# A change to a kernel

A Trainium2 kernel in raw Bass. Each change is traced through the code before it is run; then its result is given, and at the end why.

## The inputs

From the reference program:

~~~python
kernel_name = 'mk_prb_d2_jaxref_r8_49ae02'
~~~

The reference program's inputs, by name, type and shape:

~~~text
L0_attn_x: float32 [32, 256, 128]
L0_attn_W_qkv: float32 [128, 384]
L0_attn_b_qkv: float32 [384]
L0_attn_W_out: float32 [128, 128]
L0_attn_b_out: float32 [128]
L0_attn_rel_emb_k: float32 [129, 8]
L0_attn_rel_emb_v: float32 [129, 8]
L0_ffn_Wg: float32 [16, 128]
L0_ffn_We_gate: float32 [16, 64, 128]
L0_ffn_We_up: float32 [16, 64, 128]
L0_ffn_We_down: float32 [16, 128, 64]
L0_ffn_Ws_gate: float32 [256, 128]
L0_ffn_Ws_up: float32 [256, 128]
L0_ffn_Ws_down: float32 [128, 256]
L0_ffn_Wsg: float32 [1, 128]
L1_attn_q_w: float32 [128, 128]
L1_attn_k_w: float32 [128, 128]
L1_attn_v_w: float32 [128, 128]
L1_attn_o_w: float32 [128, 128]
L1_ffn_router_w: float32 [16, 128]
L1_ffn_router_b: float32 [16]
L1_ffn_w1: float32 [16, 128, 512]
L1_ffn_b1: float32 [16, 512]
L1_ffn_w2: float32 [16, 512, 128]
L1_ffn_b2: float32 [16, 128]
~~~

## The kernel

This version passes the check below. Parts that the changes do not touch are left out, as marked.

~~~python
import math
from contextlib import ExitStack
import numpy as np
import concourse.bass as bass
from concourse import mybir
from concourse.alu_op_type import AluOpType as ALU
F32 = mybir.dt.float32
BF16 = mybir.dt.bfloat16
F32R = mybir.dt.float32r
I32 = mybir.dt.int32
U32 = mybir.dt.uint32
ACT = mybir.ActivationFunctionType
AX = mybir.AxisListType
P = 128
S = 256
D = 128
H = 16
C = 8
R = 64
KT = S // P
E = 16
HID = 64
SH = 256
NK = E * HID // P + SH // P
FF = 512
EPS = 1e-5
MAGIC = 0x5F3759DF
NCHUNK = E * HID // P
NG = E + 1
# ... lines 30 to 36 stand in the diff
SLOPES = np.asarray([(2.0 ** (-8.0 / H)) ** (i + 1) for i in range(H)], np.float32)
def program(nc, io, nb, cap):
    T = nb * S
    NT = T // P
    SLOTS = E * cap
    JT = cap // P
    ctx = ExitStack()
    with ctx:
        def sb(name, shape, dt=F32):
            return ctx.enter_context(nc.sbuf_tensor(name, shape, dt))
        def sem(name):
            return ctx.enter_context(nc.semaphore(name))
        packed = nc.dram_tensor("packed", (SLOTS + 2 * T, D), F32).ap()
        expert_out = nc.dram_tensor("expert_out", (SLOTS, D), F32).ap()
        xnT0 = nc.dram_tensor("xnT0", (nb, P, S), F32).ap()
        xnT1 = nc.dram_tensor("xnT1", (nb, P, S), F32).ap()
        NU = 2 * S - 1
        rel_v_ext = nc.dram_tensor("rel_v_ext", (NU, C), F32).ap()
        gate_rows = nc.dram_tensor("gate_rows", (E + 1, 512), F32).ap()
# ... lines 56 to 63 left out
        wview, at = {}, 0
        for name, n in WEIGHTS.items():
            wview[name] = weights[:, at:at + n]
# ... lines 67 to 71 left out
        ident = cview["ident"]
# ... lines 73 to 81 left out
        with ExitStack() as pa:
            def sa(name, shape, dt=F32):
                return pa.enter_context(nc.sbuf_tensor(name, shape, dt))
            def bank_a(name):
                return pa.enter_context(nc.psum_tensor(name, [P, 512], F32))
            def sema(name):
                return pa.enter_context(nc.semaphore(name + "_f"))
# ... lines 89 to 93 left out
            U_ps = [bank_a(f"up{i}") for i in range(2)]
# ... lines 95 to 138 left out
            stored = [sema(f"xnT_stored{i}") for i in range(2)]
# ... lines 140 to 160 left out
            block = pa.enter_context(nc.Block())
            @block.sync
            def _(sp):
                def load_x(p):
                    if p >= 2:
                        sp.wait_ge(x_in[p % 2], 16 * (p // 2))
                    sp.dma_start(residual[:, TP * p:TP * p + TP, :],
                                 io["x"][W * p:W * (p + 1), :].rearrange("(n p) d -> p n d", p=P)).then_inc(x_in[p % 2], 16)
                load_x(0)
                sp.dma_start(consts[:, :], io["consts"]).then_inc(consts_in, 16)
                sp.dma_start(weights[:, :], io["weights"]).then_inc(weights_in, 16)
                load_x(1)
                sp.dma_start(ffn_in[:, :], io["ffn_in"]).then_inc(ffn_loaded, 16)
                sp.dma_start(rows[:, :], io["rows"].partition_broadcast(P)).then_inc(rows_in, 16)
                ek, ev = io["rel_k"], io["rel_v"]
                lo, n = S - 1 - R, 2 * R + 1
                sp.dma_start(rel_v_ext[lo:lo + n, :], ev).then_inc(ext_sem, 16)
                sp.dma_start(rel_v_ext[0:lo, :], ev[0:1, :].to_broadcast((lo, C))).then_inc(ext_sem, 16)
                sp.dma_start(rel_v_ext[lo + n:NU, :], ev[n - 1:n, :].to_broadcast((lo, C))).then_inc(ext_sem, 16)
                sp.dma_start(tri_f[:, :], io["tri"]).then_inc(tri_in, 16)
                for half in range(2):
                    sp.dma_start(rel_k[half * D // 2:(half + 1) * D // 2, :],
                                 bass.AP(tensor=ek.tensor, offset=0, ap=[[0, H // 2], [n, C], [1, n]])).then_inc(rel_k_in, 16)
                def broadcast_gates(p):
# ... lines 185 to 192 left out
                    for half in range(2):
                        sp.dma_start(to[each * half:each * half + each, 0:NCHUNK, :],
                                     bass.AP(tensor=gate_rows.tensor, offset=W * half, ap=[[0, each], [2 * W, NCHUNK], [1, W]])
                                     ).then_inc(gate_in[p % 2], 16)
                    sp.dma_start(to[:, NCHUNK, :], bass.AP(tensor=gate_rows.tensor, offset=W * E, ap=[[0, P], [1, W]])
                                 ).then_inc(gate_in[p % 2], 16)
                nz = 2 * NK * P
                for p in range(NP):
# ... lines 201 to 203 left out
                    sp.dma_start(xnT0[2 * p:2 * p + 2].rearrange("b p s -> p b s"),
                                 xnT[p % 2][:, :].rearrange("p (b s) -> p b s", b=2)).then_inc(stored[p % 2], 16)
                    broadcast_gates(p)
                    if p == 0:
                        sp.wait_ge(ext_sem, 48)
                        sp.dma_start(rel_v[:, :], bass.AP(tensor=rel_v_ext.tensor, offset=0, ap=[[C, P], [1, (S + P) * C]])).then_inc(rel_v_in, 16)
# ... lines 210 to 216 left out
                for i in range(2):
                    sp.wait_ge(stored[i], 16 * (NP // 2))
# ... lines 219 to 221 left out
            def _(pool):
                pool.wait_ge(rows_in, 16)
                for c in range(FIRST, NK * NP):
# ... lines 225 to 232 left out
                    if new is not None:
                        pool.wait_ge(xn_done, new + 1)
                        here = residual[:, TP * new:TP * (new + 1), :]
                        pool.tensor_tensor(here, here, rview["bout"].unsqueeze(1).to_broadcast((P, TP, D)), ALU.add).then_inc(bout_added, 1)
                    new = front_pair(c, 9)
                    if new is not None:
# ... lines 239 to 241 left out
                        pool.tensor_tensor(xnT2[new % 3][:, 1, :].bitcast(F32R), xnT[new % 2][:, :], xnT2[new % 3][:, 0, :],
                                           ALU.subtract).then_inc(parts_done, 1)
# ... lines 244 to 247 left out
            def _(act):
                for c in range(FIRST, NK * NP):
# ... lines 250 to 256 left out
                    if new is not None:
                        act.wait_ge(turned, new + 1)
                        if new >= 2:
                            act.wait_ge(stored[new % 2], 16 * (new // 2))
                            act.wait_ge(parts_done, new - 1)
                        act.copy(xnT[new % 2][:, :], M_ps[:, :]).then_inc(xnT_moved, 1)
# ... lines 263 to 265 left out
                        act.copy(xnT2[new % 3][:, 0, :].bitcast(F32R), xnT[new % 2][:, :]).then_inc(upper_done, 1)
                        if new == 0:
                            act.wait_ge(ffn_loaded, 16)
                            act.copy(ffn2[:, 0, :].bitcast(F32R), ffn_in[:, :]).then_inc(split, 1)
# ... lines 270 to 275 left out
                    if new is not None:
# ... lines 277 to 279 left out
                        act.copy(gatesT[:, :], M_ps[0:NG, :]).then_inc(gatesT_moved, 1)
            @block.vector
            def _(dve):
# ... lines 283 to 331 left out
                def gate_values(p):
# ... lines 333 to 340 left out
                    dve.tensor_tensor(gates[:, :, 0:E], oh[:, :, 0, :], oh[:, :, 1, :], ALU.add).then_inc(gates_done, 1)
                def lower_parts():
                    dve.wait_ge(ffn_loaded, 16)
                    dve.wait_ge(split, 1)
                    dve.tensor_tensor(ffn2[:, 1, :].bitcast(F32R), ffn_in[:, :], ffn2[:, 0, :], ALU.subtract).then_inc(split, 1)
                def tables():
# ... lines 347 to 357 left out
                    dve.tensor_tensor(rel_tab[:, 1, 2 * R + 1:3 * R], far[0].to_broadcast((P, R - 1)),
                                      far[1].to_broadcast((P, R - 1)), ALU.subtract).then_inc(prepared, 1)
                def add_ffn(p):
# ... lines 361 to 363 left out
                    dve.tensor_tensor(here, here, D_ps[p % 2][:, :].rearrange("p (t d) -> p t d", d=D), ALU.add).then_inc(added, 1)
                for s in range(FIRST, NK * NP):
# ... lines 366 to 375 left out
                    if front_pair(s, 10) is not None:
                        dve.tensor_tensor(gap[:, :], m8[:, :, 1], m8[:, :, 0], ALU.subtract).then_inc(gap_done, 1)
# ... lines 378 to 383 left out
                    if p >= 0:
                        dve.wait_ge(u_full, s + 1)
                        dve.tensor_tensor(hid[p % 2][:, k, :], ga[s % 2][:, :], U_ps[s % 2][:, :], ALU.mult).then_inc(hid_raw, 1)
# ... lines 387 to 410 left out
            def _(pe):
# ... lines 412 to 438 left out
                def up(p, k):
# ... lines 440 to 452 left out
                def down(p, k):
# ... lines 454 to 472 left out
        with ExitStack() as pm:
            def sm(name, shape, dt=F32):
                return pm.enter_context(nc.sbuf_tensor(name, shape, dt))
            def bank_m(name, n=1):
                return pm.enter_context(nc.psum_tensor(name, [P, 512 * n], F32))
            def semm(name):
                return pm.enter_context(nc.semaphore(name + "_m"))
# ... lines 480 to 495 left out
            bias = [[sm(f"rel_bias{qt}_{i}", [P, 4, S]) for i in range(3)] for qt in range(2)]
# ... lines 497 to 663 left out
            def _(pool):
                for qt in range(2):
                    for i in range(3):
                        pool.memset(bias[qt][i][:, :, :], 0.0).then_inc(bias_zeroed, 1)
                for i in range(2):
                    pool.memset(v_of[i][:, :, :, :], 0.0).then_inc(zeros_set, 1)
                def rows_of(p):
# ... lines 671 to 673 left out
                    pool.tensor_tensor(scat_f[:, :, :], dumpk[:, :, :], sk[:, :, :], ALU.add).then_inc(rows_known, 1)
# ... lines 675 to 704 left out
            def _(act):
                def move(name, b):
                    if name == "q":
# ... lines 708 to 710 left out
                        act.copy(q_raw[:, :], M_ps[:, 0:S]).then_inc(spare_free, 1)
# ... lines 712 to 719 left out
                    if name == "xn2T":
# ... lines 721 to 723 left out
                        act.copy(xn2T[:, :], M_ps[:, :]).then_inc(spare_free, 1)
# ... lines 725 to 729 left out
                for s in STEPS:
# ... lines 731 to 737 left out
                    if 0 <= u < NUL:
# ... lines 739 to 742 left out
                        act.copy(probsT[:, u % UB // 4, u % 4, 0, :, :].rearrange("p j q -> p (j q)"), PT_ps[:, :]).then_inc(moved0, 1)
# ... lines 744 to 746 left out
                    if 0 <= u < NUL and width(u) == S:
                        act.wait_ge(turned, halves_turned(u) + 2)
                        act.copy(probsT[:, u % UB // 4, u % 4, 1, :, :].rearrange("p j q -> p (j q)"), PT_ps[:, :]).then_inc(moved1, 1)
# ... lines 750 to 757 left out
            def _(dve):
# ... lines 759 to 786 left out
                def top_two(p):
                    n = job_no["router1", p]
                    dve.wait_ge(spare_full, n)
                    dve.tensor_tensor(logit[:, :, :], M_ps[:, 0:TP * E].rearrange("p (t e) -> p t e", e=E),
                                      rview["brouter1"].unsqueeze(1).to_broadcast((P, TP, E)), ALU.add).then_inc(spare_free, 1)
# ... lines 792 to 795 left out
                    dve.tensor_tensor(gap[:, :], m8[:, :, 1], m8[:, :, 0], ALU.subtract).then_inc(gap_done, 1)
# ... lines 797 to 804 left out
                    dve.tensor_tensor(chosen[:, :, :], oh[:, :, 0, :], oh[:, :, 1, :], ALU.add).then_inc(chosen_done, 1)
# ... lines 806 to 810 left out
                def slots(p):
# ... lines 812 to 827 left out
                    dve.tensor_scalar(dump_at[:, :, :], dump_at[:, :, :], float(TP * P), None, ALU.add).then_inc(slots_done, 1)
                def slot_weights(p):
# ... lines 830 to 833 left out
                    link(dve.tensor_tensor(slot_w[:, TP * p:TP * (p + 1), :], gk2[:, :, :],
                                           den[:, :].unsqueeze(2).to_broadcast((P, TP, 2)), ALU.mult))
# ... lines 836 to 838 left out
                for s in STEPS:
                    if 0 <= s < NUL:
# ... lines 841 to 844 left out
                        elif s == NU0:
# ... lines 846 to 848 left out
                        for j in range(4):
                            dve.tensor_tensor_reduce(neg[s % 2][:, j, 0:w], S_ps[:, 512 * j:512 * j + w],
                                                     bias_of(s)[:, j, :] if s < NU0 else alibi[:, 4 * j + s % 4, S - w:S],
                                                     1.0, 3e38, ALU.add, ALU.min, low[s % 3][:, j:j + 1]).then_inc(lowest, 1)
# ... lines 853 to 859 left out
                    if s >= 9 and s % 4 == 1 and s // 4 - 2 < 2 * nb:
# ... lines 861 to 864 left out
                        dve.tensor_tensor(z[:, g % 2, :].rearrange("p (a q) -> p a q", q=4),
                                          RV_ps[:, :].rearrange("p (a q) -> p a q", q=4),
                                          cview["mask_rel"].unsqueeze(1).to_broadcast((P, P, 4)), ALU.mult).then_inc(rel_masked, 1)
                    b, r = divmod(s, UB)
                    if 1 <= b <= NB0:
# ... lines 870 to 872 left out
                        if r == 3:
# ... lines 874 to 877 left out
                            dve.tensor_copy(rinv_c[:, :, :, :].rearrange("p t h c -> p (t h) c"),
                                            rinv[:, :, :].rearrange("p t h -> p (t h)").unsqueeze(2).to_broadcast((P, 2 * H, C))
                                            ).then_inc(inverted, 1)
                    for name, b in jobs_at.get(s - 1, ()):
                        if name == "v":
# ... lines 883 to 887 left out
                            for kt in range(KT):
                                to = v_of[b % 2][:, kt, :, :]
                                heads = bass.AP(tensor=to.tensor, offset=to.offset, ap=[to.ap[0], [D + C, 4], [32, 4], [1, C]])
                                made = M_ps[:, kt * D:(kt + 1) * D].rearrange("p (j i c) -> p i j c", i=4, c=C)
                                if b < nb:
                                    ins = dve.tensor_tensor(heads, made, rview["bv"].rearrange("p (j i c) -> p i j c", i=4, c=C), ALU.add)
# ... lines 894 to 896 left out
                        if name == "turn_b":
# ... lines 898 to 900 left out
                            if b < nb:
                                link(dve.tensor_tensor(ctx_all[:, :], M_ps[:, 0:S], ctx_s[:, :], ALU.add))
# ... lines 903 to 905 left out
                        if name == "out":
# ... lines 907 to 909 left out
                            dve.tensor_tensor(here, here, M_ps[:, 0:S].rearrange("p (a d) -> p a d", a=2), ALU.add).then_inc(spare_free, 1)
# ... lines 911 to 936 left out
            def _(pe):
                def project(name, b):
# ... lines 939 to 941 left out
                    if name == "q":
                        pe.wait_ge(xt_in[b % 2], 16 * (b // 2 + 1))
                        ins = pe.matmul(M_ps[:, 0:S], wview["wqkv"][:, 0:D] if b < nb else wview["q1"], xt[b % 2][:, :], start=True, stop=True)
                    if name == "k":
                        ins = pe.matmul(M_ps[:, 0:S], wview["wqkv"][:, D:2 * D] if b < nb else wview["k1"], xt[b % 2][:, :], start=True, stop=True)
                    if name == "v":
                        for i in range(KT):
                            ins = pe.matmul(M_ps[:, i * D:(i + 1) * D], xt[b % 2][:, i * P:(i + 1) * P],
                                            wview["wqkv"][:, 2 * D:3 * D] if b < nb else wview["v1"],
                                            start=True, stop=True)
                    if name in ("turn_a", "turn_b"):
                        if b < nb:
                            pe.wait_ge(rel_masked, 2 * b + 2)
                        if name == "turn_a" or b >= nb:
                            pe.wait_ge(inverted, b + 1)
                            for qt in range(2):
                                ins = pe.matmul(M_ps[:, S + qt * P:S + (qt + 1) * P], rinv_c[:, qt, :, :].rearrange("p h c -> p (h c)"), ident,
                                                start=True, stop=True)
                        where = z[:, :, :].rearrange("p t (g h q) -> p t g h q", g=8, q=4)
                        for t in () if b >= nb else range(0, 2) if name == "turn_a" else range(2, 4):
                            for i in range(4):
                                for j in range(4):
                                    rows = slice(32 * j, 32 * j + 32)
# ... lines 965 to 968 left out
                    if name == "out":
                        pe.wait_ge(spare_free, job_no["turn_b", b])
                        for i in range(2):
                            ins = pe.matmul(M_ps[:, i * D:(i + 1) * D], ctxT[:, i * P:(i + 1) * P], wview["wout"] if b < nb else wview["o1"], start=True, stop=True)
                    if name == "xn2T":
                        pe.wait_ge(xn2_done, b + 1)
                        for i in range(TP):
                            ins = pe.transpose(M_ps[:, i * P:(i + 1) * P], xn2[b % 2][:, i, :], ident)
                    if name == "router1":
                        pe.wait_ge(spare_free, job_no["xn2T", b])
                        for i in range(TP):
                            ins = pe.matmul(M_ps[:, i * E:(i + 1) * E], xn2T[:, i * P:(i + 1) * P], wview["wrouter1"], start=True, stop=True)
# ... lines 981 to 991 left out
                def score(u):
# ... lines 993 to 998 left out
                    for j in range(4):
                        rows = slice(32 * j, 32 * j + 32)
# ... lines 1001 to 1003 left out
                def relative(u):
# ... lines 1005 to 1007 left out
                    for j in range(4):
                        rows = slice(32 * j, 32 * j + 32)
# ... lines 1010 to 1012 left out
                def turn(u, kt):
                    if kt == 0:
                        pe.wait_ge(exped, 4 * (u + 1))
                        if u >= 1 and width(u - 1) == S:
                            pe.wait_ge(moved1, second_halves(u))
                        elif u >= 1:
                            pe.wait_ge(moved0, u)
                    else:
                        pe.wait_ge(moved0, u + 1)
                    for j in range(4):
                        ins = pe.transpose(PT_ps[:, j * P:(j + 1) * P], probs[u % 3][:, j, kt * P:(kt + 1) * P], ident)
                    ins.then_inc(turned, 1)
                def value(u):
# ... lines 1026 to 1035 left out
                    for kt in range(halves):
                        pt = probsT[:, qt, i, kt, :, :]
                        for j in range(4):
                            rows = slice(32 * j, 32 * j + 32)
# ... lines 1040 to 1058 left out
                for s in STEPS:
                    if 0 <= s - 2 < NUL:
                        turn(s - 2, 0)
# ... lines 1062 to 1065 left out
                    if 0 <= s - 2 < NUL and width(s - 2) == S:
                        turn(s - 2, 1)
                    u, ur = s + 1, s + LEAD
                    if 0 <= ur < NUL + LEAD - 1:
                        if 0 <= u - 1:
                            pe.wait_ge(lowest, 4 * u)
                        if ur >= 1:
                            pe.wait_ge(rel_moved, min(ur, NU0))
                        if 0 <= u:
                            ins = score(u)
                        if ur < NU0:
                            ins = relative(ur)
                        ins.then_inc(scored, 1)
                    for name, b in jobs_at.get(s, ()):
                        project(name, b)
        v_of = [sb(f"v1_heads{i}", [P, KT, 4, D]) for i in range(2)]
        zeros_set = sem("zeros_set")
        with ExitStack() as pc:
            def sc(name, shape, dt=F32):
                return pc.enter_context(nc.sbuf_tensor(name, shape, dt))
            def bank_c(name):
                return pc.enter_context(nc.psum_tensor(name, [P, 512], F32))
            T_ps = [bank_c(f"slotsT{i}") for i in range(2)]
# ... lines 1089 to 1199 stand in the diff
            def sbb(name, shape, dt=F32):
                return pb.enter_context(nc.sbuf_tensor(name, shape, dt))
            def bank_b(name):
                return pb.enter_context(nc.psum_tensor(name, [P, 512], F32))
            def semb(name):
                return pb.enter_context(nc.semaphore(name + "_b"))
            S_ps = [bank_b(f"scores1_{j}") for j in range(4)]
            PT_ps = [bank_b(f"probsT1_{k}") for k in range(KT)]
            O_ps = bank_b("values1")
            M_ps = bank_b("projected1")
            xt = [sbb(f"xt1_{i}", [P, S]) for i in range(2)]
            q_of = [sbb(f"q1_heads{i}", [P, 4, S]) for i in range(2)]
            q_raw = sbb("q1_raw", [P, S])
            kT = [sbb(f"kT1_{i}", [P, S]) for i in range(2)]
            neg = [sbb(f"neg_scores1_{i}", [P, 4, S]) for i in range(3)]
            low = [sbb(f"low1_{i}", [P, 4]) for i in range(3)]
            probs = [sbb(f"probs1_{i}", [P, 4, S]) for i in range(3)]
            probsT = [sbb(f"probsT1_s{i}", [P, KT, 4, P]) for i in range(3)]
# ... lines 1218 to 1270 left out
            job_no = {(name, b): n + 1 for n, (_, name, b) in enumerate(job_list)}
# ... lines 1272 to 1275 left out
            block = pb.enter_context(nc.Block())
            def store(sp, b):
                sp.wait_ge(spare_free, job_no["out", b])
                sp.dma_start(io["out"].rearrange("(b i p) d -> b p i d", i=2, p=P)[LATE + b],
                             total[b % 2][:, :, :]).then_inc(written[b % 2], 16)
            @block.sync
            def _(sp):
                for b in range(NB):
# ... lines 1284 to 1286 left out
                    if b >= 3:
                        store(sp, b - 3)
                    if b - 2 in FINISH:
                        e = FINISH.index(b - 2)
                        sp.wait_ge(done_steps, 3 * (e + 1))
                        sp.dma_start(io["out"].rearrange("(b i p) d -> b p i d", i=2, p=P)[e], done_two[:, :, :]).then_inc(done_written, 16)
                for b in range(NB - 3, NB):
                    store(sp, b)
# ... lines 1295 to 1298 left out
            def _(pool):
                def gather(b):
                    for i in range(2):
                        for k in range(2):
                            pool.indirect_dma_start(out=expert_rows[b % 2][:, i, k, :], out_offset=None, in_=expert_out,
                                                    in_offset=bass.IndirectOffsetOnAxis(ap=slot_ids[:, 2 * (LATE + b) + i, k:k + 1], axis=0)
# ... lines 1305 to 1310 left out
                def finish(e):
                    for i in range(2):
                        for k in range(2):
                            pool.indirect_dma_start(out=done_rows[:, i, k, :], out_offset=None, in_=expert_out,
                                                    in_offset=bass.IndirectOffsetOnAxis(ap=slot_ids[:, 2 * e + i, k:k + 1], axis=0)
                                                    ).then_inc(done_gathered, 16)
                    pool.wait_ge(done_gathered, 64 * (e + 1))
                    pool.tensor_tensor(done_weighted[:, :, :, :], done_rows[:, :, :, :],
                                       slot_w[:, 2 * e:2 * e + 2, :].unsqueeze(3).to_broadcast((P, 2, 2, D)), ALU.mult).then_inc(done_steps, 1)
                    pool.wait_ge(done_steps, 3 * e + 1)
                    pool.tensor_tensor(done_one[:, :, :], done_weighted[:, :, 0, :], residual[:, 2 * e:2 * e + 2, :],
                                       ALU.add).then_inc(done_steps, 1)
# ... lines 1323 to 1325 left out
                    pool.tensor_tensor(done_two[:, :, :], done_one[:, :, :], done_weighted[:, :, 1, :], ALU.add).then_inc(done_steps, 1)
                query_heads(0)
                gather(0)
                for b in range(NB):
# ... lines 1330 to 1336 left out
                    pool.tensor_tensor(weighted[:, :, :, :], expert_rows[b % 2][:, :, :, :],
                                       slot_w[:, 2 * (LATE + b):2 * (LATE + b) + 2, :].unsqueeze(3).to_broadcast((P, 2, 2, D)),
                                       ALU.mult).then_inc(rows_weighted, 1)
                    pool.wait_ge(rows_weighted, b + 1)
                    pool.tensor_tensor(with_one[:, :, :], weighted[:, :, 0, :], residual[:, 2 * (LATE + b):2 * (LATE + b) + 2, :],
                                       ALU.add).then_inc(one_added, 1)
# ... lines 1343 to 1347 left out
                    pool.tensor_tensor(with_two[b % 2][:, :, :], with_one[:, :, :], weighted[:, :, 1, :],
                                       ALU.add).then_inc(both_added, 1)
# ... lines 1350 to 1352 left out
            def _(act):
                def move(name, b):
                    n = job_no[name, b]
                    if name == "qk":
# ... lines 1357 to 1359 left out
                        act.copy(q_raw[:, :], M_ps[:, 0:S])
                        act.copy(kT[b % 2][:, :], M_ps[:, S:2 * S]).then_inc(spare_free, 1)
                    elif name == "v":
# ... lines 1363 to 1367 left out
                        for a in range(KT):
                            to = v_of[b % 2][:, a, :, :]
                            ins = act.copy(bass.AP(tensor=to.tensor, offset=to.offset, ap=[to.ap[0], [D + C, 4], [32, 4], [1, C]]),
                                           M_ps[:, a * D:(a + 1) * D].rearrange("p (j i c) -> p i j c", i=4, c=C))
                        ins.then_inc(spare_free, 1)
                for s in STEPS:
                    if 0 <= s < NU1:
# ... lines 1375 to 1380 left out
                        for j in range(2):
                            act.wait_ge(lowest, 4 * s + j + 1)
                            act.activation(probs[s % 3][:, j, 0:w], neg[s % 3][:, j, 0:w], ACT.Exp,
                                           bias=low[s % 3][:, j:j + 1], scale=-1.0,
                                           accum_out=sums[g % 2][:, j, i:i + 1]).then_inc(exped, 1)
                    u = s - 2
                    if 0 <= u < NU1 and half_of(u) == 1:
# ... lines 1388 to 1390 left out
                        act.copy(probsT[u % 3][:, 1, :, :].rearrange("p g q -> p (g q)"), PT_ps[1][:, :]).then_inc(moved1, 1)
                    if 0 <= s < NU1:
                        for j in range(2, 4):
                            act.wait_ge(lowest, 4 * s + j + 1)
                            act.activation(probs[s % 3][:, j, 0:w], neg[s % 3][:, j, 0:w], ACT.Exp,
                                           bias=low[s % 3][:, j:j + 1], scale=-1.0,
# ... lines 1397 to 1400 left out
            def _(dve):
                for s in STEPS:
# ... lines 1403 to 1411 left out
                    if 0 <= s < NU1:
# ... lines 1413 to 1418 left out
                        for j in range(4):
                            dve.tensor_tensor_reduce(neg[s % 3][:, j, 0:w], S_ps[j][:, 0:w],
                                                     alibi[:, 4 * j + i, S - w:S], 1.0, 3e38, ALU.add, ALU.min,
                                                     low[s % 3][:, j:j + 1]).then_inc(lowest, 1)
                    u = s - 2
                    if 0 <= u < NU1:
# ... lines 1425 to 1428 left out
                        if u % 4 == 3:
# ... lines 1430 to 1435 left out
                            dve.tensor_copy(rinv_c[:, :, :], rinv[:, :].unsqueeze(2).to_broadcast((P, H, C))).then_inc(inverted, 1)
                    for name, b in jobs_at.get(s - 1, ()):
                        if name == "out":
# ... lines 1439 to 1442 left out
                            dve.tensor_tensor(total[b % 2][:, :, :], M_ps[:, 0:S].rearrange("p (a d) -> p a d", a=2),
                                              with_two[b % 2][:, :, :], ALU.add).then_inc(spare_free, 1)
            @block.tensor
            def _(pe):
                def project(name, b):
# ... lines 1448 to 1450 left out
                    if name == "qk":
                        pe.wait_ge(xt_in[b % 2], 16 * (b // 2 + 1))
                        pe.matmul(M_ps[:, 0:S], wview["q1"], xt[b % 2][:, :], start=True, stop=True)
                        ins = pe.matmul(M_ps[:, S:2 * S], wview["k1"], xt[b % 2][:, :], start=True, stop=True)
                    elif name == "v":
                        for i in range(KT):
                            ins = pe.matmul(M_ps[:, i * D:(i + 1) * D], xt[b % 2][:, i * P:(i + 1) * P], wview["v1"],
                                            start=True, stop=True)
                    elif name == "out":
                        pe.wait_ge(normed, 2 * b + 2)
                        for i in range(2):
                            ins = pe.matmul(M_ps[:, i * D:(i + 1) * D], ctxT[b % 2][:, i * P:(i + 1) * P], wview["o1"],
                                            start=True, stop=True)
                    ins.then_inc(spare_full, 1)
                def score(u):
# ... lines 1466 to 1471 left out
                    for j in range(4):
                        rows = slice(32 * j, 32 * j + 32)
# ... lines 1474 to 1476 left out
                def turn(u):
                    pe.wait_ge(exped, 4 * (u + 1))
                    for kt in range(half_of(u) + 1):
                        if kt == 0 and u >= 1:
                            pe.wait_ge(moved0, u)
                        if kt == 1 and wide_before(u):
                            pe.wait_ge(moved1, wide_before(u))
                        for j in range(4):
                            ins = pe.transpose(PT_ps[kt][:, j * P:(j + 1) * P], probs[u % 3][:, j, kt * P:(kt + 1) * P], ident)
                        ins.then_inc(turned, 1)
                def value(u):
# ... lines 1488 to 1496 left out
                    for kt in range(n):
                        for j in range(4):
                            rows = slice(32 * j, 32 * j + 32)
                            ins = pe.matmul(O_ps[rows, 0:P], v_of[b % 2][:, kt, i, rows], probsT[u % 3][:, kt, j, :],
                                            start=(i == 0 and kt == 0), stop=(i == 3 and kt == n - 1), skip_group_check=True)
                    if i == 3:
                        pe.wait_ge(inverted, g + 1)
                        ins = pe.matmul(O_ps[:, P:2 * P], rinv_c[:, :, :].rearrange("p h c -> p (h c)"), ident, start=True, stop=True)
                    ins.then_inc(valued, 1)
                for s in STEPS:
                    if 0 <= s - 2 < NU1:
                        turn(s - 2)
# ... lines 1509 to 1514 left out
def shape_constants(nb, cap):
    T = nb * S
    p = np.arange(P)
    back = p[:, None] + P - np.arange(S)[None, :]
    turn = np.zeros((P, 4, 4, 32))
    for t in range(4):
        for i in range(4):
            for ch in range(C):
                turn[32 * t + np.arange(4) * C + ch, t, i, C * i + ch] = 1
    c = {
        "ident": np.eye(P),
        "iota": np.broadcast_to(np.arange(E), (P, E)),
        "dump": (E * cap + p[:, None, None] + P * np.arange(4)[None, :, None] + T * np.arange(2)[None, None, :]).reshape(P, 8),
# ... lines 1528 to 1530 left out
        "pick_head": turn.reshape(P, -1),
# ... lines 1532 to 1535 left out
    return {n: v.astype(np.float32) for n, v in named.items()}
def capacity(tokens):
    return max(1, int(math.ceil(1.25 * tokens * 2 / E)))
def kernel(**inputs):
    import concourse.bacc as bacc
    from concourse.bass_utils import run_bass_kernel_spmd
    a = {k: np.asarray(v) for k, v in inputs.items()}
    nb = a["L0_attn_x"].shape[0]
    T = nb * S
    cap = capacity(T)
    wqkv, bqkv = a["L0_attn_W_qkv"], a["L0_attn_b_qkv"]
    w = {
        "wqkv": wqkv,
        "wout": a["L0_attn_W_out"],
        "wdown": np.concatenate([a["L0_ffn_We_down"].transpose(0, 2, 1).reshape(E * HID, D), a["L0_ffn_Ws_down"].T],
                                axis=0).reshape(NK, P, D).transpose(1, 0, 2).reshape(P, NK * D),
        "wrouter0": np.concatenate([a["L0_ffn_Wg"], a["L0_ffn_Wsg"]], axis=0).T,
        "bq": bqkv[0:D].reshape(P, 1),
        "bk": bqkv[D:2 * D].reshape(P, 1),
# ... lines 1555 to 1560 stand in the diff
        "weights": np.concatenate([w[n] for n in WEIGHTS], axis=1),
        "ffn_in": np.concatenate([a["L0_ffn_We_gate"].reshape(E * HID, D), a["L0_ffn_Ws_gate"],
                                  a["L0_ffn_We_up"].reshape(E * HID, D), a["L0_ffn_Ws_up"]], axis=0).T,
# ... lines 1564 to 1570 stand in the diff
    nc = bacc.Bacc("TRN2", target_bir_lowering=False, num_devices=1)
    io = {k[3:]: nc.dram_tensor(k, v.shape, mybir.dt.from_np(v.dtype), kind="ExternalInput").ap() for k, v in arrays.items()}
    io["out"] = nc.dram_tensor("out_0", (T, D), F32, kind="ExternalOutput").ap()
    program(nc, io, nb, cap)
    r = run_bass_kernel_spmd(nc, [arrays], core_ids=[0])
    return r.results[0]["out_0"].reshape(nb, S, D)
~~~

## The check

Each version is built for the chip and then run in the instruction-level simulator with its race detector on. The run must end, and the outputs must be finite and agree with the reference within bounds. A version can fail by a data race, a semaphore race, a deadlock, NaN or inf, wrong values, a read of memory that it has not written, or a refusal by the build. The simulator fills memory that was never written with NaN and refuses most reads of bytes that still belong to an earlier tile.

## Change 1, to the kernel above

~~~diff
--- before.py
+++ after.py
@@ -30,7 +30,7 @@
 CONSTS = {"ident": P, "iota": E, "dump": 8, "distance": S, "head_scale": 4, "mask_rel": 4, "pick_head": 4 * 4 * 32}
 NCONST = sum(CONSTS.values())
 WEIGHTS = {"wqkv": 3 * D, "wout": D, "wdown": NK * D, "wrouter0": NG, "bq": 1, "bk": 1,
-           "q1": D, "k1": D, "v1": D, "o1": D, "wrouter1": E, "b1": E * FF // P}
+           "q1": D, "k1": D, "v1": D, "o1": D, "wrouter1": E, "b1": E * FF // P, "b2T": E}
 NWEIGHT = sum(WEIGHTS.values())
 ROWS = {"bv": D, "bout": D, "brouter1": E}
 NROW = sum(ROWS.values())
@@ -1089,111 +1089,204 @@
             U_ps = [bank_c(f"up_{i}") for i in range(4)]
             Y_ps = [bank_c(f"down{i}") for i in range(2)]
             FT = FF // P
-            b2 = sc("b2", [P, E, D])
+            W4 = 4 * P
             b1e = [sc(f"b1e{i}", [P, FT]) for i in range(2)]
-            b1_moved = pc.enter_context(nc.semaphore("b1_moved"))
+            b2e = [sc(f"b2e{i}", [P, 1]) for i in range(2)]
             xe = [sc(f"xe{i}", [P, JT, D]) for i in range(2)]
             w1 = [sc(f"w1_{i}", [P, FF]) for i in range(2)]
             w2 = [sc(f"w2_{i}", [P, FT, D]) for i in range(2)]
-            xeT = sc("xeT", [P, cap])
-            he = sc("he", [P, FT, cap])
+            w1p = [sc(f"w1_parts{i}", [P, 2, FF]) for i in range(2)]
+            w2p = [sc(f"w2_parts{i}", [P, 2, FF]) for i in range(2)]
+            xeTp = sc("xeT_parts", [P, 2, cap])
+            he = sc("he", [P, FT, W4])
+            hep = sc("he_parts", [P, 2, FT, cap])
+            yT = [sc(f"yT{i}", [P, W4]) for i in range(2)]
             ye = [sc(f"ye{i}", [P, JT, D]) for i in range(2)]
             csem = {n: pc.enter_context(nc.semaphore(n + "_c")) for n in
-                    ("b2_in", "in0", "in1", "out0", "out1", "tr", "tr_moved", "up", "gelu", "down", "y_moved")}
-            b2_in, in0, in1, out0, out1, tr, tr_moved, up, gelu, down, y_moved = csem.values()
+                    ("biases_moved", "in0", "in1", "out0", "out1", "tr", "tr_moved", "up", "gelu", "down", "y_moved",
+                     "w_upper", "w_lower", "x_upper", "h_upper", "h_lower")}
+            (biases_moved, in0, in1, out0, out1, tr, tr_moved, up, gelu, down, y_moved,
+             w_upper, w_lower, x_upper, h_upper, h_lower) = csem.values()
             loaded, stored = [in0, in1], [out0, out1]
             QT = [(j, min(4, JT - j)) for j in range(0, JT, 4)]
             NQ = len(QT)
+            PASSES = ((0, 0), (0, 1), (1, 0))
             with nc.Block() as block:
                 def experts(engine, body):
                     body(0, 0, True)
                     body(1, 1, True)
-                    with engine.Fori(1, E // 2) as pair:
+                    body(2, 0, False)
+                    body(3, 1, False)
+                    with engine.Fori(2, E // 2) as pair:
                         e = engine.snap(pair * 2)
                         body(e, 0, False)
                         body(e + 1, 1, False)
+                def cols(q):
+                    j0, n = QT[q]
+                    return slice(j0 * P, (j0 + n) * P)
+                def wide(q):
+                    return QT[q][1] * P
                 packed_t = packed[0:SLOTS, :].rearrange("(e p j) d -> e p j d", p=P, j=JT)
                 out_t = expert_out.rearrange("(e p j) d -> e p j d", p=P, j=JT)
                 @block.sync
                 def _(sp):
                     def body(e, i, first):
                         if not first:
-                            sp.wait_ge(down, (e - 1) * NQ)
+                            sp.wait_ge(up, (e - 2) * NQ * FT + 1)
                         sp.dma_start(xe[i][:, :, :], packed_t[bass.ds(e, 1)].rearrange("a p j d -> p (a j) d")).then_inc(loaded[i], 16)
                         sp.dma_start(w1[i][:, :], io["w1"][bass.ds(e, 1)].rearrange("a p f -> p (a f)")).then_inc(loaded[i], 16)
                         sp.dma_start(w2[i][:, :, :], io["w2"][bass.ds(e, 1)].rearrange("a (m p) d -> p (a m) d", p=P)).then_inc(loaded[i], 16)
-                        if first and i == 0:
-                            sp.dma_start(b2[:, :, :].rearrange("p e d -> p (e d)"), io["b2"].partition_broadcast(P)).then_inc(b2_in, 16)
                     experts(sp, body)
+                def all_loaded(engine, e, i, first):
+                    engine.wait_ge(loaded[i], 48 if first else e * 24 + (48 if i == 0 else 24))
                 @block.tensor
                 def _(pe):
+                    def turn(e, i, first, q):
+                        zero = first and i == 0
+                        if zero and q == 2:
+                            pe.wait_ge(tr_moved, 1)
+                        elif not zero:
+                            pe.wait_ge(tr_moved, e * 6 + q - 4)
+                        for j in range(QT[q][1]):
+                            ins = pe.transpose(T_ps[q % 2 if zero else (q + 1) % 2][:, j * P:(j + 1) * P], xe[i][:, QT[q][0] + j, :], ident)
+                        ins.then_inc(tr, 1)
+                    def down_product(e, i, one, q):
+                        pe.wait_ge(h_lower, (e - 1) * NQ * FT + (q + 1) * FT)
+                        if not (one and q < 2):
+                            pe.wait_ge(y_moved, (e - 1) * NQ + q - 1)
+                        for f in range(FT):
+                            for k, (wx, hx) in enumerate(PASSES):
+                                ins = pe.matmul(Y_ps[(1 - i + q) % 2][:, 0:wide(q)], w2p[1 - i][:, wx, f * D:(f + 1) * D].bitcast(F32R),
+                                                hep[:, hx, f, cols(q)].bitcast(F32R), start=(f == 0 and k == 0), stop=(f == FT - 1 and k == 2))
+                        ins.then_inc(down, 1)
+                    def turn_back(e, i, q, last=False):
+                        pe.wait_ge(y_moved, (e - 1) * NQ + q + 1)
+                        pe.wait_ge(tr_moved, e * 6 - 3 + (q == 2) if last else e * 6 + q - 1)
+                        for j in range(QT[q][1]):
+                            ins = pe.transpose(T_ps[q % 2][:, j * D:(j + 1) * D], yT[(1 - i + q) % 2][:, j * P:(j + 1) * P], ident)
+                        ins.then_inc(tr, 1)
+                    def up_product(e, i, first, q):
+                        zero = first and i == 0
+                        pe.wait_ge(tr_moved, q + 1 if zero else e * 6 + q - 2)
+                        if q == 0:
+                            pe.wait_ge(w_lower, e + 1)
+                        for f in range(FT):
+                            if not (zero and q == 0):
+                                pe.wait_ge(gelu, (e * NQ + q) * FT + f - FT + 1)
+                            for k, (wx, xx) in enumerate(PASSES):
+                                ins = pe.matmul(U_ps[f][:, 0:wide(q)], w1p[i][:, wx, f * P:(f + 1) * P].bitcast(F32R),
+                                                xeTp[:, xx, cols(q)].bitcast(F32R), start=(k == 0), stop=(k == 2))
+                            ins.then_inc(up, 1)
                     def body(e, i, first):
-                        pe.wait_ge(loaded[i], 48 if first else e * 24 + (48 if i == 0 else 24))
-                        for q, (j0, n) in enumerate(QT):
-                            if not (first and i == 0 and q < 2):
-                                pe.wait_ge(tr_moved, e * NQ + q - 1)
-                            for j in range(n):
-                                ins = pe.transpose(T_ps[(i * NQ + q) % 2][:, j * P:(j + 1) * P], xe[i][:, j0 + j, :], ident)
-                            ins.then_inc(tr, 1)
-                        for q, (j0, n) in enumerate(QT):
-                            pe.wait_ge(tr_moved, e * NQ + q + 1)
-                            for f in range(FT):
-                                if not (first and i == 0 and q == 0):
-                                    pe.wait_ge(gelu, (e * NQ + q) * FT + f - FT + 1)
-                                pe.matmul(U_ps[f][:, 0:n * P], w1[i][:, f * P:(f + 1) * P], xeT[:, j0 * P:(j0 + n) * P],
-                                          start=True, stop=True).then_inc(up, 1)
-                        for q, (j0, n) in enumerate(QT):
-                            pe.wait_ge(gelu, (e * NQ + q + 1) * FT)
-                            if not (first and i == 0 and q < 2):
-                                pe.wait_ge(y_moved, e * NQ + q - 1)
-                            for j in range(n):
-                                for f in range(FT):
-                                    ins = pe.matmul(Y_ps[(i * NQ + q) % 2][:, j * D:(j + 1) * D],
-                                                    he[:, f, (j0 + j) * P:(j0 + j + 1) * P], w2[i][:, f, :],
-                                                    start=(f == 0), stop=(f == FT - 1))
-                            ins.then_inc(down, 1)
+                        zero, one = first and i == 0, first and i == 1
+                        all_loaded(pe, e, i, first)
+                        for q in range(NQ):
+                            turn(e, i, first, q)
+                        if not zero:
+                            down_product(e, i, one, 0)
+                            down_product(e, i, one, 1)
+                            turn_back(e, i, 0)
+                            down_product(e, i, one, 2)
+                            turn_back(e, i, 1)
+                        up_product(e, i, first, 0)
+                        if not zero:
+                            turn_back(e, i, 2)
+                        up_product(e, i, first, 1)
+                        up_product(e, i, first, 2)
                     experts(pe, body)
+                    down_product(E, 0, False, 0)
+                    down_product(E, 0, False, 1)
+                    turn_back(E, 0, 0, True)
+                    down_product(E, 0, False, 2)
+                    turn_back(E, 0, 1, True)
+                    turn_back(E, 0, 2, True)
+                b1v = wview["b1"].rearrange("p (e f) -> p e f", f=FT)
+                b2v = wview["b2T"]
                 @block.scalar
                 def _(act):
+                    def move_down(e, i, one, q, last=False):
+                        act.wait_ge(down, (e - 1) * NQ + q + 1)
+                        if q == 2:
+                            act.wait_ge(tr, e * 6 + (-2 if last else 1))
+                        elif not one:
+                            act.wait_ge(tr, e * 6 + q - 4)
+                        act.activation(yT[(1 - i + q) % 2][:, 0:wide(q)], Y_ps[(1 - i + q) % 2][:, 0:wide(q)], ACT.Identity,
+                                       bias=b2e[1 - i][:, 0:1]).then_inc(y_moved, 1)
                     def body(e, i, first):
-                        for q, (j0, n) in enumerate(QT):
+                        zero, one = first and i == 0, first and i == 1
+                        act.copy(b1e[i][:, :], b1v[:, bass.ds(e, 1), :].rearrange("p a f -> p (a f)"))
+                        act.copy(b2e[i][:, :], b2v[:, bass.ds(e, 1)]).then_inc(biases_moved, 1)
+                        act.wait_ge(biases_moved, e + 1)
+                        all_loaded(act, e, i, first)
+                        if not first:
+                            act.wait_ge(down, (e - 1) * NQ)
+                        act.copy(w1p[i][:, 0, :].bitcast(F32R), w1[i][:, :])
+                        act.copy(w2p[i][:, 0, :].bitcast(F32R), w2[i][:, :, :].rearrange("p f d -> p (f d)")).then_inc(w_upper, 1)
+                        for q in range(NQ):
+                            act.wait_ge(tr, q + 1 if zero else e * 6 + q - 2)
+                            if q == 0 and not zero:
+                                act.wait_ge(up, e * NQ * FT)
+                            act.copy(xeTp[:, 0, cols(q)].bitcast(F32R), T_ps[q % 2 if zero else (q + 1) % 2][:, 0:wide(q)]).then_inc(x_upper, 1)
+                        if not zero:
+                            for q in range(NQ):
+                                move_down(e, i, one, q)
+                        for q in range(NQ):
                             for f in range(FT):
                                 act.wait_ge(up, (e * NQ + q) * FT + f + 1)
-                                if q == 0 and f == 0 and not (first and i == 0):
-                                    act.wait_ge(down, e * NQ)
-                                act.activation(he[:, f, j0 * P:(j0 + n) * P], U_ps[f][:, 0:n * P], ACT.Gelu,
+                                if not (zero and q == 0):
+                                    act.wait_ge(h_lower, (e * NQ + q) * FT + f - FT + 1)
+                                act.activation(he[:, f, 0:wide(q)], U_ps[f][:, 0:wide(q)], ACT.Gelu,
                                                bias=b1e[i][:, f:f + 1]).then_inc(gelu, 1)
-                    b1v = wview["b1"].rearrange("p (e f) -> p e f", f=FT)
-                    def with_bias(e, i, first):
-                        act.copy(b1e[i][:, :], b1v[:, bass.ds(e, 1), :].rearrange("p a f -> p (a f)")).then_inc(b1_moved, 1)
-                        act.wait_ge(b1_moved, e + 1)
-                        body(e, i, first)
-                    experts(act, with_bias)
+                    experts(act, body)
+                    for q in range(NQ):
+                        move_down(E, 0, False, q, True)
                 @block.vector
                 def _(dve):
+                    def move_back(e, i, early, q, last=False):
+                        dve.wait_ge(tr, e * 6 + q + (-2 if last else 1))
+                        if q == 0 and not early:
+                            dve.wait_ge(stored[1 - i], e * 8 + 8 * i - 16)
+                        j0, n = QT[q]
+                        dve.tensor_copy(ye[1 - i][:, j0:j0 + n, :], T_ps[q % 2][:, 0:n * D].rearrange("p (j d) -> p j d", d=D)).then_inc(tr_moved, 1)
                     def body(e, i, first):
-                        for q, (j0, n) in enumerate(QT):
-                            dve.wait_ge(tr, e * NQ + q + 1)
-                            if q == 0 and not (first and i == 0):
-                                dve.wait_ge(up, e * NQ * FT)
-                            dve.tensor_copy(xeT[:, j0 * P:(j0 + n) * P], T_ps[(i * NQ + q) % 2][:, 0:n * P]).then_inc(tr_moved, 1)
-                        for q, (j0, n) in enumerate(QT):
-                            dve.wait_ge(down, e * NQ + q + 1)
-                            if first and i == 0 and q == 0:
-                                dve.wait_ge(b2_in, 16)
-                            if q == 0 and not first:
-                                dve.wait_ge(stored[i], e * 8 if i == 0 else (e - 1) * 8)
-                            dve.tensor_tensor(ye[i][:, j0:j0 + n, :], Y_ps[(i * NQ + q) % 2][:, 0:n * D].rearrange("p (j d) -> p j d", d=D),
-                                              b2[:, bass.ds(e, 1), :].to_broadcast((P, n, D)), ALU.add).then_inc(y_moved, 1)
+                        zero = first and i == 0
+                        early = isinstance(e, int) and e < 3
+                        for q in range(NQ):
+                            dve.wait_ge(x_upper, e * NQ + q + 1)
+                            dve.tensor_tensor(xeTp[:, 1, cols(q)].bitcast(F32R), T_ps[q % 2 if zero else (q + 1) % 2][:, 0:wide(q)],
+                                              xeTp[:, 0, cols(q)], ALU.subtract).then_inc(tr_moved, 1)
+                        if not zero:
+                            for q in range(NQ):
+                                move_back(e, i, early, q)
+                        for q in range(NQ):
+                            for f in range(FT):
+                                dve.wait_ge(gelu, (e * NQ + q) * FT + f + 1)
+                                if f == 0 and not zero:
+                                    dve.wait_ge(down, (e - 1) * NQ + q + 1)
+                                dve.tensor_copy(hep[:, 0, f, cols(q)].bitcast(F32R), he[:, f, 0:wide(q)]).then_inc(h_upper, 1)
+                                dve.wait_ge(h_upper, (e * NQ + q) * FT + f + 1)
+                                dve.tensor_tensor(hep[:, 1, f, cols(q)].bitcast(F32R), he[:, f, 0:wide(q)], hep[:, 0, f, cols(q)],
+                                                  ALU.subtract).then_inc(h_lower, 1)
                     experts(dve, body)
+                    for q in range(NQ):
+                        move_back(E, 0, False, q, True)
                 @block.gpsimd
                 def _(pool):
+                    def store(e, i, last=False):
+                        pool.wait_ge(tr_moved, e * 6 + (0 if last else 3))
+                        pool.dma_start(out_t[bass.ds(e - 1, 1)].rearrange("a p j d -> p (a j) d"), ye[1 - i][:, :, :]).then_inc(stored[1 - i], 16)
                     def body(e, i, first):
-                        pool.wait_ge(y_moved, (e + 1) * NQ)
-                        pool.dma_start(out_t[bass.ds(e, 1)].rearrange("a p j d -> p (a j) d"), ye[i][:, :, :]).then_inc(stored[i], 16)
+                        zero = first and i == 0
+                        pool.wait_ge(w_upper, e + 1)
+                        pool.tensor_tensor(w1p[i][:, 1, :].bitcast(F32R), w1[i][:, :], w1p[i][:, 0, :], ALU.subtract)
+                        pool.tensor_tensor(w2p[i][:, 1, :].bitcast(F32R), w2[i][:, :, :].rearrange("p f d -> p (f d)"), w2p[i][:, 0, :],
+                                           ALU.subtract).then_inc(w_lower, 1)
+                        if not zero:
+                            store(e, i)
                     for i in range(2):
                         pool.memset(v_of[i][:, :, :, :], 0.0).then_inc(zeros_set, 1)
                     experts(pool, body)
+                    store(E, 0, True)
                     for i in range(2):
                         pool.wait_ge(stored[i], 16 * (E // 2))
         with ExitStack() as pb:
@@ -1555,6 +1648,7 @@
         "q1": a["L1_attn_q_w"], "k1": a["L1_attn_k_w"], "v1": a["L1_attn_v_w"], "o1": a["L1_attn_o_w"],
         "wrouter1": a["L1_ffn_router_w"].T,
         "b1": a["L1_ffn_b1"].reshape(E, FF // P, P).transpose(2, 0, 1).reshape(P, -1),
+        "b2T": a["L1_ffn_b2"].T,
     }
     arrays = {
         "x": a["L0_attn_x"].reshape(T, D),
@@ -1564,7 +1658,7 @@
         "rows": np.concatenate([bqkv[2 * D:3 * D], a["L0_attn_b_out"], a["L1_ffn_router_b"]]),
         "rel_k": a["L0_attn_rel_emb_k"].T,
         "rel_v": a["L0_attn_rel_emb_v"],
-        "w1": a["L1_ffn_w1"], "w2": a["L1_ffn_w2"], "b2": a["L1_ffn_b2"].reshape(-1),
+        "w1": a["L1_ffn_w1"], "w2": a["L1_ffn_w2"],
         **shape_constants(nb, cap),
     }
     arrays = {"in_" + k: np.ascontiguousarray(v) for k, v in arrays.items()}
~~~

### Trace

1. The hunks, in order.
 - `WEIGHTS` gains `"b2T": E`, which is 16 columns (64 bytes a partition).
 - The buffers lose `b2` and `xeT`. They gain `b2e`, `w1p`, `w2p`, `xeTp`, `hep` and `yT`, and `he` shrinks to `W4` columns. The semaphores gain `biases_moved`, `w_upper`, `w_lower`, `x_upper`, `h_upper` and `h_lower`, and lose `b2_in` and `b1_moved`.
 - `experts` peels four bodies, then runs `Fori(2, E // 2)`.
 - The sync queue waits on `up`.
 - PE runs `turn`, delayed `down_product`, `turn_back` and `up_product`.
 - ACT makes upper parts, `yT` and Gelu. DVE makes lower parts, moves `ye` back and splits `he`. Pool makes the weights' lower parts and stores.
 - The host adds `b2T` and drops `b2`.

2. Shapes. The literals `e * 6` and `q == 2` need NQ = 3, so JT must be 9 to 12. With nb = 32, T = 8192, cap = 1280, JT = 10 and QT = (0,4),(4,4),(8,2), with widths 512, 512, 256. A 512-wide fp32 output fills one bank. T 2 + U 4 + Y 2 makes 8 banks, as many as exist.

3. Space. The expert phase holds xe 10240, w1 4096, w2 4096, w1p 8192, w2p 8192, xeTp 10240, he 8192, hep 40960, yT 4096, ye 10240 and about 40 for the biases: near 108.6 KB. Outer tensors that can be sized include residual 32768, consts 3712, weights about 9.7 KB, rows 1088 and v_of 8192. Other outer declarations are left out, so no total forms; the known part is far below the roughly 208 KiB usable.

4. Is `b2T` written before use? `a["L1_ffn_b2"].T` is [128, 16]. The host concatenates by `WEIGHTS` order, as `wview` slices. `b2v[:, bass.ds(e, 1)]` is [P, 1], and the output channel d is the partition of `yT`, so the bias is per partition as ACT takes it. `act.wait_ge(biases_moved, e + 1)` orders both copies before any read on ACT.

5. T_ps banks and `tr`. Body 0 gives tr 1, 2, 3 on banks 0, 1, 0. Body e gives turns 6e-2, 6e-1, 6e on banks 1, 0, 1, then turn_backs 6e+1, 6e+2, 6e+3 on banks 0, 1, 0. Banks alternate throughout, so fill n needs `tr_moved` ≥ n-2. The turn waits `e * 6 + q - 4`: n-2. turn_back waits `e * 6 + q - 1`: n-2. The tail has n = 94, 95, 96 and waits 93, 93, 94 against needs of 92, 93, 94. No bank is refilled early.

6. Could ACT and DVE collide on one T bank? ACT copies the upper part, and DVE waits `x_upper, e * NQ + q + 1` before reading that bank. Only DVE increments `tr_moved`, after its own read, so the PE refill follows both.

7. xeTp reuse. ACT's q = 0 copy waits `up, e * NQ * FT`; e = 4 gives 48, all of bodies 0 to 3. DVE's lower write follows `x_upper`. up_product waits `e * 6 + q - 2`, the index of that subtract, so both halves are present.

8. Loads. Sync for e waits `(e - 2) * NQ * FT + 1`, the first up of expert e-2. On PE that follows the transposes of xe[i], and it waited `w_lower` for that expert. Pool's increment comes after its reads of w1 and w2, and it waited `w_upper`, so ACT's reads are done too. Is this earlier refill, replacing the wait on `down`, safe for w2? The down products now read `w2p`, not `w2`, which closes it. Load counts: e = 2 gives 96, e = 3 gives 96, e = 14 gives 384; each equals 48 times the loads in that slot. The next load cannot start before ACT and PE pass their waits.

9. Weight parts. ACT rewrites w1p[i] and w2p[i] after `down, (e - 1) * NQ`. Body e-1 finishes expert e-2's downs, at a count of 3(e-1); its ups are earlier in PE order. Pool's lower writes follow `w_upper`. Only pool's second subtract increments; does that cover the first? Each Q7 core is in order and completion joins all eight, so both parts of w1p stand before `w_lower`.

10. Down and yT. Down n = 3(e-1)+q+1 uses bank (1-i+q)%2: body 1 has 0, 1, 0 and body 2 has 1, 0, 1. The wait `(e - 1) * NQ + q - 1` is n-2. For yT, q = 0 overwrites the slot of expert e-2's q = 1, turned at 6e-4; `e * 6 + q - 4` matches, and q = 1 gives 6e-3. For q = 2 the reader is this body's turn_back 0 at 6e+1, which is the wait; in the tail it is 6E-2 = 94, also matching. The first two in body 1 are fresh.

11. he and hep. The Gelu for (q, f) waits `h_lower` of the previous q at the same f; one value serves both DVE reads because the subtract increments last. DVE overwrites hep columns q after `down, (e - 1) * NQ + q + 1`. The subtract follows `h_upper`, so the same-engine read-after-write that the Trainium skill's VectorE page warns about is fenced.

12. Deadlock, body e. PE's third turn needs DVE's first subtract, hence ACT's first x copy, which needs body e-1's ups: already issued. down 0 and 1 need the `h_lower` of e-1. turn_back 0 needs move_down 0, after ACT's three x copies: available. ACT's move_down 2 needs tr 6e+1, and PE issues turn_back 0 before down 2. up 0 needs `w_lower`; pool makes it before its store. turn_back 2 needs move_back 0. up 1 at f needs Gelu q = 0, which needs only the earlier body's `h_lower`. up 2 needs Gelu q = 1, which needs DVE past move_back 2, released by turn_back 2 before up 1. No cycle.

13. Stores. Pool waits `e * 6 + 3`, the last move_back. DVE reuses ye[1-i] after `e * 8 + 8 * i - 16`: e = 3 gives 16 (expert 0), e = 4 gives 16 (expert 1), E gives 112 (seven odd stores). `early` skips only e = 1 and 2, whose buffers are fresh. Each slot gets 8 stores, ending at 128 as the final wait asks.

14. Operands and arithmetic. Pool reads and writes SBUF only. DVE takes one PSUM input. Each F32R matmul operand is written through an F32R bitcast, in the style of `ffn2` and `xnT2`. Output [d, slot] is w2ᵀh, then transposed back into `ye[p, j, d]`, keeping the slot order of `xe`. Three of the four cross products are kept, and the dropped lower-by-lower term is tiny. Accumulation starts at f = 0, k = 0 alone in a private bank.

15. Weighing. No fault was found. Residual risks are the unprinted SBUF total and builder checks. The riskiest new access is the early reload of w1/w2/xe, closed by `pe.wait_ge(w_lower, e + 1)` ahead of the first `up`. The forecast is a pass.

Verdict before the run: it passes the check (chance of passing: 86 in 100).

### Result

The version passed the check.

## Why change 1 passed

A near version deadlocked:

~~~text
DeadlockException: Deadlock detected!
simulate(): machine quiescent with 13 timeline(s) still parked — deadlock:
  Core 0: PE waits for DVE, DVE waits for PE.
  The program has branches, so an instruction said to be still to come may never run.
  Core 0: PE is stuck at I-34836 (Matmult, kernel.py:1166): tr_moved_c (Sem185) is 93 and must be >= 95. DVE I-35901 (TensorCopy, kernel.py:1250) would add 1, but comes 1 instruction after I-35900, where DVE is stuck; 2 more instructions would add to it.
[cut]
~~~

From that version to this one:

~~~diff
--- before.py
+++ after.py
@@ -1160,7 +1160,7 @@
                                                 hep[:, hx, f, cols(q)].bitcast(F32R), start=(f == 0 and k == 0), stop=(f == FT - 1 and k == 2))
                         ins.then_inc(down, 1)
-                    def turn_back(e, i, q):
+                    def turn_back(e, i, q, last=False):
                         pe.wait_ge(y_moved, (e - 1) * NQ + q + 1)
-                        pe.wait_ge(tr_moved, e * 6 + q - 1)
+                        pe.wait_ge(tr_moved, e * 6 - 3 + (q == 2) if last else e * 6 + q - 1)
                         for j in range(QT[q][1]):
                             ins = pe.transpose(T_ps[q % 2][:, j * D:(j + 1) * D], yT[(1 - i + q) % 2][:, j * P:(j + 1) * P], ident)
@@ -1197,16 +1197,16 @@
                     down_product(E, 0, False, 0)
                     down_product(E, 0, False, 1)
-                    turn_back(E, 0, 0)
+                    turn_back(E, 0, 0, True)
                     down_product(E, 0, False, 2)
-                    turn_back(E, 0, 1)
-                    turn_back(E, 0, 2)
+                    turn_back(E, 0, 1, True)
+                    turn_back(E, 0, 2, True)
                 b1v = wview["b1"].rearrange("p (e f) -> p e f", f=FT)
                 b2v = wview["b2T"]
                 @block.scalar
                 def _(act):
-                    def move_down(e, i, one, q):
+                    def move_down(e, i, one, q, last=False):
                         act.wait_ge(down, (e - 1) * NQ + q + 1)
                         if q == 2:
-                            act.wait_ge(tr, e * 6 + 1)
+                            act.wait_ge(tr, e * 6 + (-2 if last else 1))
                         elif not one:
                             act.wait_ge(tr, e * 6 + q - 4)
@@ -1240,9 +1240,9 @@
                     experts(act, body)
                     for q in range(NQ):
-                        move_down(E, 0, False, q)
+                        move_down(E, 0, False, q, True)
                 @block.vector
                 def _(dve):
-                    def move_back(e, i, early, q):
-                        dve.wait_ge(tr, e * 6 + q + 1)
+                    def move_back(e, i, early, q, last=False):
+                        dve.wait_ge(tr, e * 6 + q + (-2 if last else 1))
                         if q == 0 and not early:
                             dve.wait_ge(stored[1 - i], e * 8 + 8 * i - 16)
@@ -1270,9 +1270,9 @@
                     experts(dve, body)
                     for q in range(NQ):
-                        move_back(E, 0, False, q)
+                        move_back(E, 0, False, q, True)
                 @block.gpsimd
                 def _(pool):
-                    def store(e, i):
-                        pool.wait_ge(tr_moved, e * 6 + 3)
+                    def store(e, i, last=False):
+                        pool.wait_ge(tr_moved, e * 6 + (0 if last else 3))
                         pool.dma_start(out_t[bass.ds(e - 1, 1)].rearrange("a p j d -> p (a j) d"), ye[1 - i][:, :, :]).then_inc(stored[1 - i], 16)
                     def body(e, i, first):
@@ -1287,5 +1287,5 @@
                         pool.memset(v_of[i][:, :, :, :], 0.0).then_inc(zeros_set, 1)
                     experts(pool, body)
-                    store(E, 0)
+                    store(E, 0, True)
                     for i in range(2):
                         pool.wait_ge(stored[i], 16 * (E // 2))
~~~

The place most easily broken is the tail after the loop. It has turn_backs but no turns. Body 0 makes 3 fills of `T_ps` and bodies 1 to 15 make 6 each, so `tr` and `tr_moved` stand at 93 when the tail starts and can end only at 96. Body formulas evaluated at e = 16 assume three turns that never come.

The near version shows this. Its `turn_back(E, 0, 0)` waits `e * 6 + q - 1` = 95, and the message has PE stuck with `tr_moved_c` at 93, needing 95. DVE is stuck just before TensorCopy I-35901; from the code, likely on `tr` ≥ 97. ACT's 97 for q = 2 and Pool's 99 also exceed 96.

With `last=True`, PE waits 93, 93, 94, DVE 94, 95, 96, ACT's q = 2 waits 94 and Pool 96. Each can be met.

They are also sufficient. Body 15 fills banks 0, 1, 0 as 91 to 93, and the tail starts on bank 0 again. Fill 94 therefore needs 93 moved, 95 needs 92, and 96 needs 94. `e * 6 - 3 + (q == 2)` gives at least that. The rule comes from the code and the message: a wait's count must be reachable and must cover the slot's last reader.

On a chip. No chip run of this version is shown, and a pass in the simulator leaves that open.

The trace in hindsight. The forecast was right. Step 5 decided it, with the tail counts in steps 10 and 13, but two statements in step 5 are false. "Banks alternate throughout": fills 93 and 94 are both on bank 0. "against needs of 92, 93, 94": the needs are 93, 92, 94; the printed waits 93, 93, 94 still meet them.

Step 12 walked only a body, so the tail's liveness was not traced whole. DVE's tail waits of 94, 95 and 96 were never stated. Step 3 rested on left-out declarations. The pass settles the doubts about space and builder checks in step 15, for this build.

To carry over. When a software-pipelined loop gets a drain that runs only part of the body, recompute every semaphore count there from the increments actually issued, and recheck which buffer slot the drain starts on, since the body's alternation may not continue.
